# A change to a kernel

A Trainium2 kernel in raw Bass. Each change is traced through the code before it is run; then its result is given, and at the end why.

## The kernel

This version passes the check below. Parts that the changes do not touch are left out, as marked.

~~~python
from contextlib import ExitStack
import numpy as np
import concourse.bass as bass
from concourse import mybir
P = 128
F32 = mybir.dt.float32
U32 = mybir.dt.uint32
I32 = mybir.dt.int32
BF16 = mybir.dt.bfloat16
ALU = mybir.AluOpType
ACT = mybir.ActivationFunctionType
LOG_EXP = "natural_log_exp_and_others"
SILU = "silu_and_others"
AX = mybir.AxisListType.X
D = 64
C = 64
HID = 128
LOW = 16
PAIRS = 2
R = 4
E = 8
FF = 512
FB = FF // P
ROWS = 256
XW = HID + 2
NORM_EPS = 1e-6
LN_EPS = 1e-5
GATE_NORMALIZER = 16.0
C_IDENT, C_MASK, C_TRI, C_IOTA = 0, 128, 192, 320
C_EPS_HEAD, C_EPS_LN, C_BASE = 328, 329, 330
C_ONES = C_BASE + 8
C_GOAL = C_ONES + 8
C_PAD = C_GOAL + 8
# ... lines 34 to 40 stand in the diff
C_RW = C_GN + 1
C_RB = C_RW + E
C_HALF = C_RB + E
C_LEAST = C_HALF + 2
C_END = C_LEAST + E
def build(nc, x, wq, wk, wv, wo, wg, wgate, wup, wdown, consts, out):
    S, L, _ = x.shape
    NC = L // C
    NT = L // P
    T = S * L
    CAP = T + ROWS
    TILES = 2 * T // ROWS + E - 1 + LAST_LEAST
    TC = T // P // TJ
    ctx = ExitStack()
    with ctx:
        def sb(name, shape, dt=F32):
            return ctx.enter_context(nc.sbuf_tensor(name, shape, dt))
        def ps(name, shape):
            return ctx.enter_context(nc.psum_tensor(name, shape, F32))
        def sem(name):
            return ctx.enter_context(nc.semaphore(name))
        xs_dram = nc.dram_tensor("expert_rows", (E * CAP + ROWS, XW), F32).ap()
        ys_dram = nc.dram_tensor("expert_out", (2 * T + ROWS, HID), F32).ap()
        x1_dram = nc.dram_tensor("after_attention", (T, HID), F32).ap()
        cst = sb("cst", [P, C_END])
        wq_sb = sb("wq_sb", [P, PAIRS, R, P])
        wk_sb = sb("wk_sb", [P, PAIRS, P])
        wv_sb = sb("wv_sb", [P, 2 * PAIRS * D])
        wo_sb = sb("wo_sb", [P, PAIRS * R, HID])
# ... lines 70 to 74 left out
        wdown_sb = sb("wdown_sb", [P, E, FB, HID])
# ... lines 76 to 89 left out
        xa = sb("xa", [P, NT, HID])
        xr = sb("xr", [P, NT, HID])
        xn = sb("xn", [P, NT, HID])
        xnT = sb("xnT", [P, L])
        arena = sb("arena", [P, TC, TJ, HID])
        flat = arena[:].rearrange("p n j h -> p (n j h)")
# ... lines 96 to 119 left out
        an = sb("an", [P, NT, HID])
        x1 = sb("x1", [P, NT, HID])
# ... lines 122 to 128 left out
        both = sb("both", [P, NT, E], BF16)
        place = sb("place", [P, NT, E])
        base = sb("base", [P, E])
        placed = sb("placed", [P, 2, NT, E])
        rowf = sb("rowf", [P, 2, NT])
        rowi = sb("rowi", [P, 2, NT], U32)
        last_rowi = sb("last_rowi", [P, 2, NT], U32)
        diff = sb("diff", [P, NT])
        ediff = sb("ediff", [P, NT])
        den = sb("den", [P, NT])
        gts = sb("gts", [P, 2, NT])
        goal = sb("goal", [P, 2, NT])
        later = sb("later", [P, 2, NT])
        cnt = sb("cnt", [P, E])
        cnt_i = sb("cnt_i", [P, E], I32)
        til_i = sb("til_i", [P, E], I32)
        til = sb("til", [P, E])
        cum = sb("cum", [P, E])
        cum_i = sb("cum_i", [P, E], U32)
        end_i = sb("end_i", [P, E], U32)
        xt = sb("xt", [P, 2, XW])
        tail_next = sb("tail_next", [P, 2, 2])
        tail = sb("tail", [P, 2, 2])
        xtT = sb("xtT", [P, ROWS])
        y = sb("y", [P, 2, HID])
        sil = kJ[:].rearrange("p n j -> p (n j)").rearrange("p (f n) -> p f n", f=FB)
        hT = vJ[:].rearrange("p n a j -> p (n a j)")[:, 0:FB * ROWS].rearrange("p (f n) -> p f n", f=FB)
        tst = sb("tst", [P, 2, TJ, 6])
# ... lines 157 to 164 stand in the diff
        ya = pieces(qT[:].rearrange("p a n r c -> p (a n r c)"), kT[:].rearrange("p n a j -> p (n a j)"),
                    aT[:].rearrange("p n a j -> p (n a j)"), S_mid[:].rearrange("p n a j -> p (n a j)"))
        yb = pieces(wgate_sb[:].rearrange("p e f -> p (e f)"), wup_sb[:].rearrange("p e f -> p (e f)"))
        pS = ps("pA", [P, 2, PAIRS * R * C])
        pA = [pS[:, n, :].rearrange("p (a c) -> p a c", a=PAIRS) for n in range(2)]
        pR = ps("pO", [P, 2, 4 * P])
        pO = [pR[:, n, :].rearrange("p (k v) -> p k v", v=P) for n in range(2)]
        pJ = [ps(f"pJ{n}", [P, 512]) for n in range(2)]
        pT = ps("pT", [P, 512])
# ... lines 174 to 179 stand in the diff
        key_bank = [pO[0][:].rearrange("p k v -> p (k v)"), pO[1][:].rearrange("p k v -> p (k v)")]
        UPTO = [4, NC - 1]
        merge_bank = [pW[:, 0:HID], pJ[0][:, 0:HID], pW[:, 0:HID], pW[:, 0:HID]]
        def gate_bank(j, p):
            return pO[p][:].rearrange("p k v -> p (k v)") if at_start(j) else pJ[0][:]
        def state_turn(n):
            c = n // 2 - 1 if n % 2 == 0 and n >= 2 else None
            return c
        block = ctx.enter_context(nc.Block())
        tail_ready = sem("tail_ready")
        goal_ready = sem("goal_ready")
        copied = sem("copied")
        last_copied = sem("last_copied")
        tail_next_ready = sem("tail_next_ready")
        tail_kept = sem("tail_kept")
        y_free = sem("y_free")
# ... lines 196 to 206 stand in the diff
        kv_in = sem("kv_in")
        q_in = sem("q_in")
        rest_in = sem("rest_in")
        nbg2_made = sem("nbg2_made")
        scan_made = sem("scan_made")
        blank_made = sem("blank_made")
        own_ready = sem("own_ready")
        zeros_made = sem("zeros_made")
        const_made = sem("const_made")
        xa_in = sem("xa_in")
        xr_in = sem("xr_in")
        x1_out = sem("x1_out")
        xn_stat = sem("xn_stat")
        xn_rstd = sem("xn_rstd")
        xn_lnv = sem("xn_lnv")
        xn_ready = sem("xn_ready")
        xnT_psum = sem("xnT_psum")
        xnT_ready = sem("xnT_ready")
        w12_psum = sem("w12_psum")
        w12_ready = sem("w12_ready")
        z_psum = sem("z_psum")
        absz_ready = sem("absz_ready")
        relz_ready = sem("relz_ready")
        ez_ready = sem("ez_ready")
        lz_ready = sem("lz_ready")
        gate_ready = sem("gate_ready")
        run_ready = sem("run_ready")
# ... lines 234 to 295 left out
        tail_in = sem("tail_in")
# ... lines 297 to 308 left out
        c_lnv = sem("c_lnv")
        c_rstd = sem("c_rstd")
        c_norm = sem("c_norm")
        c_res = sem("c_res")
# ... lines 313 to 318 left out
        def settle(eng):
            eng.sem_inc(settled, 1)
# ... lines 321 to 324 left out
        def wide(ap, *shape):
            return ap.to_broadcast(list(shape))
# ... lines 327 to 329 left out
        BIG = [(wgate_sb, wgate), (wup_sb, wup), (wdown_sb, wdown)]
        ysum = ys_dram[0:2 * T].rearrange("(k p n m) h -> k n p (m h)", k=2, p=P, m=TJ)
        @block.sync
        def _(sp):
# ... lines 334 to 342 left out
            for dst, src in BIG:
                sp.dma_start(dst[:], src).then_inc(tail_in, 16)
            def sequence(i, ahead, last=False):
# ... lines 346 to 352 left out
                if last:
# ... lines 354 to 356 left out
                    for e in range(E):
                        first = sp.value_load(end_i[0:1, e:e + 1], min_val=e * CAP, max_val=e * CAP + T - L)
                        sp.dma_start(xs_dram[bass.ds(first, PAD_ROWS * P)].rearrange("(p a) h -> p a h", p=P),
# ... lines 360 to 375 left out
            def load_rows(first):
                sp.dma_start(xt[:], xs_dram[bass.ds(first, ROWS)].rearrange("(t p) h -> p t h", p=P))\
                  .then_inc(xt_in, 16)
            def load_tile(e, t):
                sp.wait_ge(xt_psum, FIRST + t)
                settle(sp)
                sp.wait_ge(tail_next_ready, FIRST + t)
                settle(sp)
                if e == 0:
                    load_rows(t * ROWS)
                else:
                    load_rows(nc.s_assert_within(
                        (t - ends[e - 1]) * ROWS + e * CAP, min_val=e * CAP, max_val=(e + 1) * CAP - ROWS,
                        skip_runtime_bounds_check_because="tile t of expert e lies in its own rows"))
            for e in range(E):
                with sp.Fori(0 if e == 0 else ends[e - 1], ends[e]) as t:
                    load_tile(e, t)
            total = ends[E - 1]
            sp.wait_ge(xt_psum, FIRST + total)
            settle(sp)
            sp.wait_ge(tail_next_ready, FIRST + total)
            settle(sp)
            load_rows(E * CAP)
            sp.wait_ge(xt_in, total * 16 + 16)
            settle(sp)
            ob = out.rearrange("s l h -> (s l) h").rearrange("(p n m) h -> n p (m h)", p=P, m=TJ)
            sp.wait_ge(y_out, total * 32)
            settle(sp)
# ... lines 404 to 413 stand in the diff
        def _(pe):
            mm, tr = nc.tensor.matmul, nc.tensor.transpose
            def norm_transposes(j, routed=False):
                pe.wait_ge(xn_ready, j * NT + NT)
                if routed:
                    pe.wait_ge(an_ready, (j - 1) * NT)
                for t in range(NT):
                    last = tr(pW[:, t * P:(t + 1) * P], xn[:, t, :], ident)
                last.then_inc(xnT_psum, 1)
            def gate_weights():
                mm(pT[:, 0:PAIRS * P], wg_sb[:, 0:P], wg_sb[:, P:P + PAIRS * P], start=True, stop=True)\
                    .then_inc(w12_psum, 1)
            def gate_logits(j, p):
                if p == 0:
                    pe.wait_ge(xnT_ready, j + 1)
                elif not at_start(j):
                    pe.wait_ge(relz_ready, j * 2 + 1)
                mm(gate_bank(j, p), w12_sb[:, p, :], xnT[:], start=True, stop=True).then_inc(z_psum, 1)
            def project_keys(j, routed=False):
                if not at_start(j):
                    pe.wait_ge(relz_ready, j * 2 + 2)
                if not at_start(j):
                    pe.wait_ge(an_ready, j * NT - 2)
                for p in range(PAIRS):
                    if p == 1 and routed:
                        pe.wait_ge(base_ready, FIRST + j - 1)
# ... lines 440 to 465 left out
            def state_updates(j):
# ... lines 467 to 469 left out
                for c in range(NC - 1):
                    for p in range(PAIRS):
                        for h in range(2):
                            rows = slice(p * C, p * C + C)
# ... lines 474 to 476 left out
            def scores(i, c):
# ... lines 478 to 482 left out
                for n in (c, c + 1):
                    for p in range(PAIRS):
                        for h in range(2):
                            rows = slice(h * D, h * D + D)
# ... lines 487 to 552 left out
            def router_transposes(i, n, rows, tiles=WHOLE):
                pe.wait_ge(x1n_ready, FIRST + i * NT + tiles[-1] + 1)
                for t in tiles:
                    last = tr(pJ[1][:, t * P:(t + 1) * P], rows[:, 0, t, 0:HID], ident)
# ... lines 557 to 603 left out
                key_transposes(i + 1)
                merge_heads(i, NT - 1, True)
                state_updates(i + 1)
                project_queries(i + 1)
            turn(0, False)
            with pe.Fori(1, S - 1) as i:
                turn(i, True)
            chunks(S - 1, False, True)
            pe.wait_ge(base_ready, FIRST + S - 1)
            router_transposes(S - 1, S - 1, last_rows, HALVES[0])
            out_transposes(S - 1, NC - 1)
            logits(S - 1, HALVES[0])
            merge_heads(S - 1, NT - 1, False)
            ranks(S - 1, HALVES[0])
            pe.wait_ge(base_ready, FIRST + S)
            router_transposes(S - 1, S, last_rows, HALVES[1])
            logits(S, HALVES[1])
            ranks(S, HALVES[1])
            def rows_transposed(t):
                pe.wait_ge(xt_in, t * 16 + 16)
                for k in range(2):
                    last = tr(pT[:, k * P:(k + 1) * P], xt[:, k, 0:HID], ident)
                last.then_inc(xt_psum, 1)
            pe.wait_ge(tail_in, 16 * len(BIG))
            pe.wait_ge(counts_ready, 1)
            bank = [pA[0][:].rearrange("p a c -> p (a c)"), pA[1][:].rearrange("p a c -> p (a c)"),
                    pJ[0][:], pJ[1][:]]
# ... lines 631 to 636 stand in the diff
                    for f in range(FB):
                        pe.wait_ge(h_ready, FIRST + t * FB)
                        mm(bank[f][:, 0:ROWS], wgate_sb[:, e, f * P:(f + 1) * P], xtT[:], start=True, stop=True)
                        mm(bank[f][:, ROWS:2 * ROWS], wup_sb[:, e, f * P:(f + 1) * P], xtT[:],
                           start=True, stop=True).then_inc(up_psum, 1)
                    rows_transposed(t + 1)
                    pe.wait_ge(y_ready, FIRST + t * 2)
                    for f in range(FB):
                        pe.wait_ge(h_ready, FIRST + t * FB + f + 1)
                        for k in range(2):
                            last = mm(ybank[k], hT[:, f, k * P:(k + 1) * P], wdown_sb[:, e, f, :],
                                      start=(f == 0), stop=(f == FB - 1))
                    last.then_inc(y_psum, 1)
            halves = [slice(0, W // 2), slice(W // 2, W)]
            def lower_experts(n):
                pe.wait_ge(a_in[n], 16)
                if n == 0:
                    pe.wait_ge(h_ready, FIRST + ends[E - 1] * FB)
                elif n == 2:
                    pe.wait_ge(xt_ready, ends[E - 1] + 1)
# ... lines 657 to 664 stand in the diff
                pe.wait_ge(b_in[n], 16)
                for half in range(2):
                    mm(eight[n % DEEP * 2 + half], ident, yb[n][:, halves[half]], start=False, stop=True)\
                        .then_inc(c_sum, 1)
            for n in range(DEEP):
                lower_experts(n)
            for n in range(DEEP):
                upper_experts(n)
            for n in range(DEEP, TC):
                lower_experts(n)
                upper_experts(n)
        @block.scalar
        def _(act):
            a = nc.scalar.activation
            def eps(col):
                return cst[:, col:col + 1]
            def norm_rstd(j):
                act.wait_ge(xn_stat, j * 2 * NT + 2 * NT)
                a(lnv[:, 0, :], mv[:, 0, :, 1], ACT.Ln, bias=eps(C_EPS_LN)).then_inc(xn_lnv, 1)
                act.wait_ge(xn_lnv, j + 1)
                a(rstd[:, 0, :], lnv[:, 0, :], ACT.Exp, scale=-0.5).then_inc(xn_rstd, 1)
            def norm_T(j):
                act.wait_ge(xnT_psum, j + 1)
                a(xnT[:], pW[:], ACT.Copy).then_inc(xnT_ready, 1)
            def gates(j, p):
                gate_abs(j, p)
                gate_relu(j, p)
            def gate_abs(j, p):
# ... lines 693 to 695 left out
                a(absz[:, p, :], gate_bank(j, p), ACT.Abs, bias=bg2_sb[:, p:p + 1]).then_inc(absz_ready, 1)
            def gate_relu(j, p):
                a(relz[:, p, :], gate_bank(j, p), ACT.Relu, scale=-1.0, bias=nbg2_sb[:, p:p + 1])\
# ... lines 699 to 702 left out
            def gate_exp(j, p):
                act.wait_ge(absz_ready, j * 2 + p + 1)
                a(absz[:, p, :], absz[:, p, :], ACT.Exp, scale=-1.0).then_inc(ez_ready, 1)
            def gate_log(j, p):
                act.wait_ge(ez_ready, j * 2 + p + 1)
                a(absz[:, p, :], absz[:, p, :], ACT.Ln, bias=1.0).then_inc(lz_ready, 1)
# ... lines 709 to 711 left out
            def key_decays(j, p):
                act.wait_ge(rel_ready, j * 2 + p + 1)
                a(shrink[:, p, :], rel[:, p, :], ACT.Exp, scale=1.0 / GATE_NORMALIZER).then_inc(decay_ready, 1)
            def query_decays(j, p):
                a(grow[:, p, :], rel[:, p, :], ACT.Exp, scale=-1.0 / GATE_NORMALIZER).then_inc(decay_ready, 1)
            def steps_of(j):
                act.wait_ge(steplog_ready, j + 1)
                a(step[:, :, 0:NC - 1], step_log[:, :, 0:NC - 1], ACT.Exp,
                  scale=-1.0 / GATE_NORMALIZER).then_inc(step_ready, 1)
            def values(j, groups=range(NT // 2)):
                for g in groups:
                    act.wait_ge(v_psum, j * 2 + g + 1)
                    tiles = vJ[:, 4 * g:4 * g + 4, :, :].rearrange("p (t o) q d -> p t o q d", o=2)
                    for odd in range(2):
                        came = slice(odd * C, odd * C + C)
                        for p in range(PAIRS):
                            goes = slice(p * C, p * C + C)
                            a(tiles[goes, :, odd, :, p * D:p * D + D],
                              pA[g][came, :, :].rearrange("p t (q h d) -> p t q h d", h=2, d=D)[:, :, p, :, :],
                              ACT.Copy).then_inc(v_ready, 1)
# ... lines 732 to 735 left out
            def head_scale(i, c):
                act.wait_ge(ss_ready, i * NC + c + 1)
                a(lnss[:, c % 2, :], ss[:, c % 2, :], ACT.Ln, scale=1.0 / D, bias=eps(C_EPS_HEAD))\
                    .then_inc(lnss_ready, 1)
                act.wait_ge(lnss_ready, i * NC + c + 1)
                a(rs[:, c % 2, :], lnss[:, c % 2, :], ACT.Exp, scale=-0.5).then_inc(rs_ready, 1)
            def out_T(i, c):
                act.wait_ge(ot_psum, i * NC + c + 1)
                a(oT[:, (c // 2) % 2, :, c % 2, :], pT[:].rearrange("p (b c) -> p b c", c=C), ACT.Copy,
                  scale=gn_sb[:, 0:1]).then_inc(ot_ready, 1)
            def merged_rstd(i, t):
                act.wait_ge(w_stat, (i * NT + t) * 2 + 2)
                a(lnv[:, 1, t:t + 1], mv[:, 1, t, 1:2], ACT.Ln, bias=eps(C_EPS_LN)).then_inc(w_lnv, 1)
                act.wait_ge(w_lnv, i * NT + t + 1)
                a(rstd[:, 1, t:t + 1], lnv[:, 1, t:t + 1], ACT.Exp, scale=-0.5).then_inc(w_rstd, 1)
# ... lines 751 to 787 left out
            def router_rstd(i, n, tiles=WHOLE):
                part = slice(tiles[0], tiles[-1] + 1)
                act.wait_ge(r_aggr, i * NT + tiles[-1] + 1)
                a(lnv[:, 2, part], mv[:, 2, part, 1], ACT.Ln, bias=eps(C_EPS_LN)).then_inc(r_lnv, 1)
                act.wait_ge(r_lnv, n + 1)
                a(rstd[:, 2, part], lnv[:, 2, part], ACT.Exp, scale=-0.5).then_inc(r_rstd, 1)
            def router_T(n, tiles=WHOLE):
                act.wait_ge(x1nT_psum, n + 1)
                a(x1nT[:, tiles[0]:tiles[-1] + 1, :].rearrange("p t j -> p (t j)"),
                  pJ[1][:, tiles[0] * P:(tiles[-1] + 1) * P], ACT.Copy).then_inc(x1nT_ready, 1)
            def router_exp(n, tiles=WHOLE):
                part = slice(tiles[0], tiles[-1] + 1)
                act.wait_ge(diff_ready, n + 1)
                a(ediff[:, part], diff[:, part], ACT.Exp).then_inc(ediff_ready, 1)
            def copy_last_rows(tiles):
                part = slice(tiles[0], tiles[-1] + 1)
                act.wait_ge(x1n_ready, FIRST + (S - 1) * NT + tiles[-1] + 1)
                a(last_rows[:, 1, part, 0:HID], last_rows[:, 0, part, 0:HID], ACT.Copy).then_inc(last_copied, 1)
# ... lines 806 to 848 left out
            a(xtT[:], pT[:, 0:ROWS], ACT.Copy).then_inc(xt_ready, 1)
            def tile(t, fetch=None):
                for f in range(FB):
                    act.wait_ge(up_psum, t * FB + f + 1)
                    act.wait_ge(h_ready, FIRST + t * FB)
                    a(sil[:, f, :], bank[f][:, 0:ROWS], ACT.Silu).then_inc(silu_ready, 1)
                act.wait_ge(xt_psum, FIRST + t + 2)
                a(xtT[:], pT[:, 0:ROWS], ACT.Copy).then_inc(xt_ready, 1)
                if fetch is not None:
                    fetch()
                act.wait_ge(y_psum, FIRST + t + 1)
                act.wait_ge(y_free, FIRST + t)
                act.wait_ge(tail_kept, FIRST + t + 1)
                for k in range(2):
                    a(y[:, k, :], pO[k][:, 0, :], ACT.Copy, scale=tail[:, k, 0:1]).then_inc(y_ready, 1)
            x1b = x1_dram.rearrange("(p n j) h -> n p j h", p=P, j=TJ)
            act.wait_ge(x1_out, FIRST + 16 * S)
            def after_attention(n):
                act.dma_start(arena[:, n, :, :], x1b[n]).then_inc(x1_back, 16)
            def lower_rows(u):
                for n in range(u * NT, u * NT + NT):
                    act.dma_start(ya[n], ysum[0, n]).then_inc(a_in[n], 16)
            for n in range(TC):
                tile(n, lambda n=n: after_attention(n))
            lower = act.value_load(cum_i[0:1, E - 2:E - 1], min_val=T // ROWS, max_val=TILES - LAST_LEAST)
            with act.Fori(TC, lower) as t:
                tile(t)
            tile(lower)
            for u in range(1, LAST_LEAST):
                tile(lower + u, lambda u=u: lower_rows(u - 1))
            with act.Fori(lower + LAST_LEAST, total) as t:
                tile(t)
            act.preload_act_table_set(LOG_EXP)
            def row_rstd(n):
                act.wait_ge(c_stat, (n + 1) * 2 * TJ)
# ... lines 884 to 900 stand in the diff
            def norm_stats(j):
                dve.wait_ge(xa_in, j * 16 + 16)
                if not at_start(j):
                    dve.wait_ge(xn_ready, j * NT)
                for t in range(NT):
                    v.bn_stats(st[:, 0, t, :], xa[:, t, :]).then_inc(xn_stat, 1)
                dve.wait_ge(xn_stat, j * 2 * NT + NT)
                settle(dve)
                for t in range(NT):
                    v.bn_aggr(mv[:, 0, t, :], st[:, 0, t, :]).then_inc(xn_stat, 1)
            def gate_scan(j, p):
                dve.wait_ge(gate_ready, j * 2 + p + 1)
                v.tensor_tensor_scan(run[:, p, :], in_chunk[:], relz[:, p, :], 0.0, ALU.mult, ALU.add)\
                    .then_inc(run_ready, 1)
            def gate_steps(j):
                dve.wait_ge(rel_ready, j * 2 + 2)
                mid = C // 2 - 1
                rn = run[:].rearrange("p a (n c) -> p a n c", c=C)
                ln = rel[:].rearrange("p a (n c) -> p a n c", c=C)
                v.tensor_tensor(step_log[:, :, 0:NC - 1], ln[:, :, 0:NC - 1, C - 1], rn[:, :, 1:NC, mid], ALU.add)\
                    .then_inc(steplog_ready, 1)
            def keys(j):
                for p in range(PAIRS):
                    dve.wait_ge(decay_ready, j * 4 + 2 * p + 1)
                    dve.wait_ge(k_psum, j * 2 + p + 1)
                    v.scalar_tensor_tensor(
                        out=kT[:, :, p, :], in0=pJ[p][:].rearrange("p (n c) -> p n c", c=C), scalar=0.0,
                        in1=shrink[:, p, :].rearrange("p (n c) -> p n c", c=C),
                        op0=ALU.max, op1=ALU.mult).then_inc(k_ready, 1)
# ... lines 930 to 935 left out
            def query(j, b):
                dve.wait_ge(decay_ready, j * 4 + 4)
                dve.wait_ge(q_psum, j * 8 + b + 1)
                v.scalar_tensor_tensor(
                    out=qT[:, b // R, :, b % R, :], in0=four[b % 4].rearrange("p (n c) -> p n c", c=C),
                    scalar=0.0, in1=grow[:, b // R, :].rearrange("p (n c) -> p n c", c=C),
                    op0=ALU.max, op1=ALU.mult).then_inc(q_ready, 1)
            def state(j, c):
# ... lines 944 to 948 left out
                else:
                    dve.wait_ge(raw_ready, j * (NC - 1) + c)
                    for p in range(PAIRS):
                        ins = v.scalar_tensor_tensor(
                            out=S_raw[:, c, p, :], in0=S_raw[:, c - 1, p, :],
                            scalar=step[:, p, c - 1:c], in1=came[:, p, :], op0=ALU.mult, op1=ALU.add)
# ... lines 955 to 969 left out
            def mask(i, c):
                dve.wait_ge(a_psum, i * (NC // 2) + c // 2 + 1)
                half = slice(c % 2 * R * C, (c % 2 + 1) * R * C)
                v.tensor_tensor(
                    aT[:, c % 2, :, :].rearrange("p h (r c) -> p h r c", c=C),
                    pS[:, :, half].rearrange("p h (r c) -> p h r c", c=C),
                    wide(causal.unsqueeze(1).unsqueeze(1), P, 2, R, C), ALU.mult).then_inc(a_ready, 1)
            def head_norm(i, c, last=False):
                dve.wait_ge(sq_ready, i * NC + c + 1)
                v.tensor_reduce(ss[:, c % 2, :], sq[:, c % 2, :].rearrange("p (n d) -> p n d", d=D), AX, ALU.add)\
# ... lines 980 to 985 left out
                v.tensor_tensor(
                    on[:, c % 2, :, :].rearrange("p k (h d) -> p (k h) d", d=D),
                    pO[c % 2][:].rearrange("p k (h d) -> p (k h) d", d=D),
                    wide(rs[:, c % 2, :].unsqueeze(2), P, 8, D), ALU.mult).then_inc(on_ready, 1)
# ... lines 990 to 999 left out
            def merged_apply(i, t):
                dve.wait_ge(w_rstd, i * NT + t + 1)
                dve.wait_ge(x1_ready, FIRST + i * NT)
                v.tensor_scalar(an[:, t, :], merge_bank[t], mv[:, 1, t, 0:1], rstd[:, 1, t:t + 1],
                                ALU.subtract, ALU.mult).then_inc(an_ready, 1)
# ... lines 1005 to 1048 left out
            def last_residual(t):
# ... lines 1050 to 1054 left out
                v.tensor_tensor(x1[:, t, :], an[:, t, :], xr[:, t, :], ALU.add).then_inc(x1_ready, 1)
            def last_norm(n, tiles):
                dve.wait_ge(r_rstd, n + 1)
                for t in tiles:
                    v.tensor_scalar(last_rows[:, 0, t, 0:HID], x1[:, t, :], mv[:, 2, t, 0:1], rstd[:, 2, t:t + 1],
                                    ALU.subtract, ALU.mult).then_inc(x1n_ready, 1)
            def choose(i, n, tiles=WHOLE):
                part = slice(tiles[0], tiles[-1] + 1)
                m = len(tiles)
                dve.wait_ge(logit_psum, n + 1)
                v.tensor_tensor(logit[:, part, :],
                                pJ[1][:, tiles[0] * E:(tiles[-1] + 1) * E].rearrange("p (t e) -> p t e", e=E),
                                wide(rb_sb.unsqueeze(1), P, m, E), ALU.add).then_inc(logit_ready, 1)
# ... lines 1068 to 1075 left out
                v.tensor_tensor(diff[:, part], top[:, part, 1], top[:, part, 0], ALU.subtract).then_inc(diff_ready, 1)
# ... lines 1077 to 1079 left out
                for k in range(2):
                    v.tensor_tensor(pick[:, k, part, :], wide(iota8.unsqueeze(1), P, m, E),
                                    wide(top_f[:, part, k:k + 1], P, m, E), ALU.is_equal).then_inc(pick_ready, 1)
                dve.wait_ge(pick_ready, n * 2 + 2)
                v.tensor_tensor(both[:, part, :], pick[:, 0, part, :], pick[:, 1, part, :], ALU.add)\
# ... lines 1085 to 1088 left out
            def weigh(n, rows, tiles=WHOLE):
                part = slice(tiles[0], tiles[-1] + 1)
                dve.wait_ge(ediff_ready, n + 1)
                v.tensor_scalar(den[:, part], ediff[:, part], 1.0, None, ALU.add).then_inc(den_ready, 1)
# ... lines 1093 to 1095 left out
                v.tensor_tensor(gts[:, 1, part], gts[:, 0, part], ediff[:, part], ALU.mult).then_inc(g2_ready, 1)
                dve.wait_ge(later_ready, n * 2 + 2)
                v.scalar_tensor_tensor(out=rows.bitcast(U32)[:, :, part, HID + 1], in0=later[:, :, part],
                                       scalar=float(T), in1=goal[:, :, part], op0=ALU.mult, op1=ALU.add)\
                    .then_inc(tail_ready, 1)
                dve.wait_ge(g2_ready, n + 1)
                v.tensor_copy(rows[:, :, part, HID], gts[:, :, part]).then_inc(tail_ready, 1)
            def next_goals(n):
                dve.wait_ge(tail_ready, n * 2 + 2)
                v.tensor_scalar(goal[:], goal[:], float(L), None, ALU.add).then_inc(goal_ready, 1)
            def places(n, rows_at, tiles=WHOLE):
                part = slice(tiles[0], tiles[-1] + 1)
# ... lines 1108 to 1110 left out
                v.tensor_tensor(place[:, part, :],
                                pJ[1][:, tiles[0] * E:(tiles[-1] + 1) * E].rearrange("p (t e) -> p t e", e=E),
                                wide(base[:].unsqueeze(1), P, m, E), ALU.add).then_inc(place_ready, 1)
                dve.wait_ge(place_ready, n + 1)
                v.tensor_tensor(base[:], base[:], pJ[1][:, NT * E:(NT + 1) * E], ALU.add).then_inc(base_ready, 1)
                v.tensor_tensor(placed[:, :, part, :], pick[:, :, part, :],
                                wide(place[:, part, :].unsqueeze(1), P, 2, m, E), ALU.mult).then_inc(placed_ready, 1)
                dve.wait_ge(placed_ready, n + 1)
                v.tensor_reduce(rowf[:, :, part], placed[:, :, part, :], AX, ALU.add).then_inc(rowf_ready, 1)
# ... lines 1120 to 1123 left out
            v.tensor_scalar(nbg2_sb[:], bg2_sb, -1.0, None, ALU.mult).then_inc(nbg2_made, 1)
            dve.wait_ge(xn_rstd, 1)
            for t in range(NT):
                v.tensor_scalar(xn[:, t, :], xa[:, t, :], mv[:, 0, t, 0:1], rstd[:, 0, t:t + 1],
                                ALU.subtract, ALU.mult).then_inc(xn_ready, 1)
# ... lines 1129 to 1135 left out
            v.tensor_copy(zeros[:].bitcast(U32)[:, :, HID + 1], cst[:, C_PAD:C_PAD + PAD_ROWS]).then_inc(const_made, 1)
            dve.wait_ge(scan_made, 2)
            mid = C // 2 - 1
            for p in range(PAIRS):
                dve.wait_ge(lz_ready, p + 1)
                dve.wait_ge(relz_ready, p + 1)
                v.tensor_tensor(relz[:, p, :], relz[:, p, :], absz[:, p, :], ALU.add).then_inc(gate_ready, 1)
# ... lines 1143 to 1145 left out
                v.tensor_tensor(rel[:, p, :].rearrange("p (n c) -> p n c", c=C), r3,
                                wide(r3[:, :, mid:mid + 1], P, NC, C), ALU.subtract).then_inc(rel_ready, 1)
# ... lines 1148 to 1157 left out
            turn(0, False)
            with dve.Fori(1, S - 1) as i:
                turn(i, True)
            chunks(S - 1, False, True)
            choose(S - 1, S - 1, HALVES[0])
            merged_stats(S - 1, NT - 1)
            places(S - 1, last_rowi, HALVES[0])
            merged_apply(S - 1, NT - 1)
            last_residual(NT - 1)
            router_stats(S - 1, HALVES[1])
            weigh(S - 1, last_rows, HALVES[0])
            last_norm(S, HALVES[1])
            choose(S - 1, S, HALVES[1])
            weigh(S, last_rows, HALVES[1])
            places(S, last_rowi, HALVES[1])
            steps = [0]
            def link(ins):
                steps[0] += 1
                ins.then_inc(dve_step, 1)
                dve.wait_ge(dve_step, steps[0])
            dve.wait_ge(base_ready, FIRST + S + 1)
            link(v.tensor_tensor(cnt[:], base[:], cst[:, C_BASE:C_BASE + E], ALU.subtract))
            link(v.tensor_scalar(cnt[:], cnt[:], float(ROWS - 1), None, ALU.add))
            link(v.tensor_copy(cnt_i[:], cnt[:]))
            link(v.tensor_scalar(til_i[:], cnt_i[:], ROWS.bit_length() - 1, None, ALU.arith_shift_right))
            link(v.tensor_copy(til[:], til_i[:]))
            link(v.tensor_tensor(til[:], til[:], cst[:, C_LEAST:C_LEAST + E], ALU.max))
# ... lines 1185 to 1190 stand in the diff
            bank = [pA[0][:].rearrange("p a c -> p (a c)"), pA[1][:].rearrange("p a c -> p (a c)"),
                    pJ[0][:], pJ[1][:]]
            with dve.Fori(0, total) as t:
                for f in range(FB):
                    dve.wait_ge(silu_ready, t * FB + f + 1)
                    if f == 0:
                        dve.wait_ge(y_psum, FIRST + t)
                    v.tensor_tensor(hT[:, f, :], bank[f][:, ROWS:2 * ROWS], sil[:, f, :], ALU.mult)\
                        .then_inc(h_ready, 1)
                dve.wait_ge(y_free, FIRST + t)
                dve.wait_ge(tail_next_ready, FIRST + t + 1)
                v.tensor_copy(tail[:].bitcast(U32), tail_next[:].bitcast(U32)).then_inc(tail_kept, 1)
                dve.wait_ge(tail_kept, FIRST + t + 1)
                dve.wait_ge(xt_in, t * 16 + 32)
                v.tensor_copy(tail_next[:].bitcast(U32), xt[:, :, HID:XW].bitcast(U32)).then_inc(tail_next_ready, 1)
            def row_stats(n):
                for half in range(2):
                    dve.wait_ge(c_sum, 2 * n + half + 1)
                    for j in range(half * NT, half * NT + NT):
# ... lines 1210 to 1238 stand in the diff
            def norm_apply(j):
                pool.wait_ge(xn_rstd, j + 1)
                settle(pool)
                if not at_start(j):
                    pool.wait_ge(xnT_psum, j)
                    settle(pool)
                for t in range(NT):
                    g.tensor_scalar(xn[:, t, :], xa[:, t, :], mv[:, 0, t, 0:1], rstd[:, 0, t:t + 1],
                                    ALU.subtract, ALU.mult).then_inc(xn_ready, 1)
            def gate_sum(j, p):
                pool.wait_ge(lz_ready, j * 2 + p + 1)
                settle(pool)
                pool.wait_ge(relz_ready, j * 2 + p + 1)
                settle(pool)
                g.tensor_tensor(relz[:, p, :], relz[:, p, :], absz[:, p, :], ALU.add).then_inc(gate_ready, 1)
            def gate_relative(j, p):
                pool.wait_ge(run_ready, j * 2 + p + 1)
                settle(pool)
                if not at_start(j):
                    pool.wait_ge(decay_ready, j * 4 - 2 + 2 * p)
                    settle(pool)
                mid = C // 2 - 1
                r3 = run[:, p, :].rearrange("p (n c) -> p n c", c=C)
                g.tensor_tensor(rel[:, p, :].rearrange("p (n c) -> p n c", c=C), r3,
                                wide(r3[:, :, mid:mid + 1], P, NC, C), ALU.subtract).then_inc(rel_ready, 1)
            def router_norm(i):
                pool.wait_ge(r_rstd, i + 1)
                settle(pool)
                for t in range(NT):
                    g.tensor_scalar(x1n[:, 0, t, 0:HID], x1[:, t, :], mv[:, 2, t, 0:1], rstd[:, 2, t:t + 1],
                                    ALU.subtract, ALU.mult).then_inc(x1n_ready, 1)
            def mids(j, merging=None, after={}):
                pool.wait_ge(step_ready, j + 1)
                settle(pool)
                g.tensor_tensor(own_step[:, :, 0:NC - 1, :], wide(step[:, :, 0:NC - 1].unsqueeze(3), P, PAIRS, NC - 1, 2),
                                wide(own_half.unsqueeze(1).unsqueeze(1), P, PAIRS, NC - 1, 2), ALU.mult)\
# ... lines 1275 to 1277 left out
                for c in range(NC - 1):
                    pool.wait_ge(raw_ready, j * (NC - 1) + c + 1)
                    settle(pool)
                    g.tensor_tensor(S_mid[:, c + 1, :, :].rearrange("p a (h v) -> p a h v", h=2),
                                    wide(S_raw[:, c, :, :].unsqueeze(2), P, PAIRS, 2, D),
                                    wide(own_step[:, :, c, :].unsqueeze(3), P, PAIRS, 2, D), ALU.mult)\
# ... lines 1284 to 1288 left out
            def residual(i, t):
# ... lines 1290 to 1298 left out
                g.tensor_tensor(x1[:, t, :], an[:, t, :], xr[:, t, :], ALU.add).then_inc(x1_ready, 1)
            def copy_rows(i):
                pool.wait_ge(x1n_ready, FIRST + i * NT + NT)
                settle(pool)
                g.tensor_copy(x1n[:, 1, :, 0:HID], x1n[:, 0, :, 0:HID]).then_inc(copied, 1)
# ... lines 1304 to 1365 left out
            turn(0, False, True)
            mids(1, 0)
            def turn_and_mids(i):
                turn(i, True, True)
                mids(i + 1, i, {2: (2, 0), 3: (2, 1), 4: (3, 0), 5: (3, 1)})
            turn_and_mids(1)
            with pool.Fori(2, S - 1) as i:
                turn_and_mids(i)
            turn(S - 1, True, False)
            for t in range(NT):
                for k in range(2):
                    if t > 0:
                        pool.wait_ge(late[k], t * 16)
                        settle(pool)
                    scatter(t, k, late[k])
            pool.wait_ge(pad_out, 16 * (E + 1))
            for n, tiles in enumerate(HALVES):
                scatter_last(n, tiles)
            pool.wait_ge(counts_ready, 1)
            total = pool.value_load(cum_i[0:1, E - 1:E], min_val=E, max_val=TILES)
            with pool.Fori(0, total) as t:
                pool.wait_ge(y_ready, FIRST + t * 2 + 2)
                settle(pool)
                for k in range(2):
                    g.indirect_dma_start(
                        out=ys_dram, in_=y[:, k, :], in_offset=None,
                        out_offset=bass.IndirectOffsetOnAxis(ap=tail[:, k, 1:2].bitcast(U32), axis=0))\
# ... lines 1393 to 1426 stand in the diff
    g = {n.removeprefix("L0_"): np.asarray(a) for n, a in inputs.items()}
    x = np.ascontiguousarray(g["attn_hidden_states"])
    cap = x.shape[0] * x.shape[1] + ROWS
    c = np.zeros((P, C_END), np.float32)
    c[:, C_IDENT:C_IDENT + P] = np.eye(P)
    c[:, C_MASK:C_MASK + C] = np.tile(np.triu(np.ones((C, C))), (2, 1))
    c[:, C_TRI:C_TRI + P] = np.triu(np.ones((P, P)), 1)
    c[:, C_IOTA:C_IOTA + E] = np.arange(E)
    c[:, C_EPS_HEAD] = D * NORM_EPS
    c[:, C_EPS_LN] = LN_EPS
    c[:, C_BASE:C_BASE + E] = np.arange(E) * cap
    c[:, C_ONES:C_ONES + E] = 1
    tokens = x.shape[0] * x.shape[1]
    c[:, C_GOAL:C_GOAL + 8] = np.arange(P)[:, None] + np.tile(np.arange(4) * P, 2)
    c[:, C_PAD:C_PAD + PAD_ROWS] = 2 * tokens + np.arange(P * PAD_ROWS).reshape(P, PAD_ROWS) % ROWS
    c[:, C_BG:C_BG + PAIRS] = g["attn_bg2"].reshape(PAIRS, P).T
    c[:, C_GN] = np.concatenate([g["attn_g_norm_weight"]] * 2)
    c[:, C_RW:C_RW + E] = g["ffn_router_w"].T
    c[:, C_HALF:C_HALF + 2] = np.repeat(np.eye(2), D, axis=0)
    c[:, C_LEAST:C_LEAST + E] = [1] * (E - 1) + [LAST_LEAST]
    c[:, C_RB:C_RB + E] = g["ffn_router_b"].reshape(1, E)
    arrays = {
        "x": x,
        "wq": g["attn_Wq"].reshape(HID, PAIRS, 2, R, D).transpose(0, 1, 3, 2, 4).reshape(HID, PAIRS, R, P),
        "wk": g["attn_Wk"].reshape(HID, PAIRS, P),
        "wv": g["attn_Wv"],
        "wo": g["attn_Wo"].reshape(PAIRS, 2, R, D, HID).transpose(1, 3, 0, 2, 4).reshape(P, PAIRS * R, HID),
# ... lines 1454 to 1456 left out
        "wdown": g["ffn_down_w"].reshape(E, HID, FB, P).transpose(3, 0, 2, 1),
# ... lines 1458 to 1466 left out
~~~

## The check

Each version is built for the chip and then run in the instruction-level simulator with its race detector on. The run must end, and the outputs must be finite and agree with the reference within bounds. A version can fail by a data race, a semaphore race, a deadlock, NaN or inf, wrong values, a read of memory that it has not written, or a refusal by the build. The simulator fills memory that was never written with NaN and refuses most reads of bytes that still belong to an earlier tile.

## Change 1, to the kernel above

~~~diff
--- before.py
+++ after.py
@@ -34,7 +34,7 @@
 PAD_ROWS = 6
 TJ = 8
 DEEP = 4
-ACT_TILES = 6
+ACT_TILES = [6, 7, 6, 7, 6, 7, 6, 3]
 LAST_LEAST = 3
 C_BG = C_PAD + PAD_ROWS
 C_GN = C_BG + PAIRS
@@ -157,8 +157,7 @@
         tmv = sb("tmv", [P, DEEP, TJ, 2])
         tln = sb("tln", [P, 2, TJ])
         trs = sb("trs", [P, DEEP, TJ])
-        tmr = sb("tmr", [P, 2, TJ])
-        toff = sb("toff", [P, DEEP, TJ])
+        down_sum = sb("down_sum", [P, E * FB])
         W = TJ * HID
         def pieces(*homes):
             return [home[:, k * W:(k + 1) * W] for home in homes for k in range(home.shape[1] // W)]
@@ -174,6 +173,12 @@
         pW = ps("pW", [P, 512])
         eight = [pA[0][:].rearrange("p a c -> p (a c)"), pA[1][:].rearrange("p a c -> p (a c)"), pJ[0][:], pJ[1][:],
                  pW[:], pT[:], pO[0][:].rearrange("p k v -> p (k v)"), pO[1][:].rearrange("p k v -> p (k v)")]
+        def by_act(n):
+            return sum(ACT_TILES[:n])
+        def added(n):
+            return -(-ACT_TILES[n] // NT)
+        def by_dve(n):
+            return n * TJ - by_act(n)
         def sum_of(n, j):
             return eight[n % DEEP * 2 + j // NT][:, j % NT * HID:(j % NT + 1) * HID]
         four = [pA[0][:].rearrange("p a c -> p (a c)"), pA[1][:].rearrange("p a c -> p (a c)"), pJ[0][:], pJ[1][:]]
@@ -196,11 +201,10 @@
         a_in = [sem(f"a_in{n}") for n in range(TC)]
         b_in = [sem(f"b_in{n}") for n in range(TC)]
         later_ready = sem("later_ready")
-        c_mr = sem("c_mr")
-        c_last = sem("c_last")
+        down_summed = sem("down_summed")
         c_norm_v = sem("c_norm_v")
         x1_back = sem("x1_back")
-        c_off = sem("c_off")
+        down_centred = sem("down_centred")
         settled = sem("settled")
         vJ_zero = sem("vJ_zero")
         first_in = sem("first_in")
@@ -404,10 +408,8 @@
             for n in range(TC):
                 sp.dma_start(yb[n], ysum[1, n]).then_inc(b_in[n], 16)
             for n in range(TC):
-                if n < TC - 1:
-                    sp.wait_ge(c_res, 2 * n + 2)
-                else:
-                    sp.wait_ge(c_last, 2)
+                sp.wait_ge(c_res, sum(added(m) for m in range(n + 1)))
+                sp.wait_ge(c_norm_v, by_dve(n + 1))
                 sp.dma_start(ob[n], ya[n]).then_inc(c_out, 16)
             sp.wait_ge(c_out, TC * 16)
         @block.tensor
@@ -631,6 +633,7 @@
             ybank = [pO[0][:, 0, :], pO[1][:, 0, :]]
             ends = [pe.value_load(cum_i[0:1, e:e + 1], min_val=e + 1, max_val=TILES) for e in range(E)]
             rows_transposed(0)
+            pe.wait_ge(down_centred, 1)
             for e in range(E):
                 with pe.Fori(0 if e == 0 else ends[e - 1], ends[e]) as t:
                     pe.wait_ge(xt_ready, t + 1)
@@ -657,8 +660,8 @@
                 elif n == 3:
                     pe.wait_ge(y_ready, FIRST + ends[E - 1] * 2)
                 elif n >= DEEP:
-                    pe.wait_ge(c_norm, (n - DEEP + 1) * ACT_TILES)
-                    pe.wait_ge(c_norm_v, (n - DEEP + 1) * (TJ - ACT_TILES))
+                    pe.wait_ge(c_norm, by_act(n - DEEP + 1))
+                    pe.wait_ge(c_norm_v, by_dve(n - DEEP + 1))
                 for half in range(2):
                     mm(eight[n % DEEP * 2 + half], ident, ya[n][:, halves[half]], start=True, stop=False)
             def upper_experts(n):
@@ -884,17 +887,16 @@
                 a(tln[:, n % 2, :], tmv[:, n % DEEP, :, 1], ACT.Ln, bias=eps(C_EPS_LN)).then_inc(c_lnv, 1)
                 act.wait_ge(c_lnv, n + 1)
                 if n >= DEEP:
-                    act.wait_ge(c_norm_v, (n - DEEP + 1) * (TJ - ACT_TILES))
+                    act.wait_ge(c_norm_v, by_dve(n - DEEP + 1))
                 a(trs[:, n % DEEP, :], tln[:, n % 2, :], ACT.Exp, scale=-0.5).then_inc(c_rstd, 1)
             row_rstd(0)
             for n in range(TC):
                 if n + 1 < TC:
                     row_rstd(n + 1)
-                act.wait_ge(c_off, n + 1)
-                for j in (*range(NT, ACT_TILES), *range(NT)):
+                act.wait_ge(c_rstd, n + 1)
+                for j in (*range(NT, ACT_TILES[n]), *range(min(NT, ACT_TILES[n]))):
                     a(ya[n][:, j * HID:(j + 1) * HID], sum_of(n, j),
-                      ACT.Identity, scale=trs[:, n % DEEP, j:j + 1], bias=toff[:, n % DEEP, j:j + 1])\
-                        .then_inc(c_norm, 1)
+                      ACT.Copy, scale=trs[:, n % DEEP, j:j + 1]).then_inc(c_norm, 1)
         @block.vector
         def _(dve):
             v = nc.vector
@@ -1185,6 +1187,13 @@
             link(v.tensor_tensor_scan(cum[:], ones_row, til[:], 0.0, ALU.mult, ALU.add))
             v.tensor_copy(cum_i[:], cum[:]).then_inc(counts_ready, 1)
             dve.wait_ge(counts_ready, 1)
+            down = wdown_sb[:].rearrange("p e f h -> p (e f) h")
+            dve.wait_ge(tail_in, 16 * len(BIG))
+            v.tensor_reduce(down_sum[:], down, AX, ALU.add).then_inc(down_summed, 1)
+            dve.wait_ge(down_summed, 1)
+            v.scalar_tensor_tensor(
+                out=down, in0=wide(down_sum[:].unsqueeze(2), P, E * FB, HID), scalar=-1.0 / HID,
+                in1=down, op0=ALU.mult, op1=ALU.add).then_inc(down_centred, 1)
             dve.wait_ge(xt_in, 16)
             v.tensor_copy(tail_next[:].bitcast(U32), xt[:, :, HID:XW].bitcast(U32)).then_inc(tail_next_ready, 1)
             total = dve.value_load(cum_i[0:1, E - 1:E], min_val=E, max_val=TILES)
@@ -1210,29 +1219,26 @@
                         v.bn_stats(tst[:, n % 2, j, :], sum_of(n, j)).then_inc(c_stat, 1)
                 dve.wait_ge(c_stat, n * 2 * TJ + TJ)
                 if n >= DEEP:
-                    dve.wait_ge(c_off, n - DEEP + 1)
+                    dve.wait_ge(c_lnv, n - DEEP + 1)
                 for j in range(TJ):
                     v.bn_aggr(tmv[:, n % DEEP, j, :], tst[:, n % 2, j, :]).then_inc(c_stat, 1)
             def normalise(n):
                 dve.wait_ge(c_rstd, n + 1)
-                dve.wait_ge(c_norm, n * ACT_TILES + ACT_TILES - NT)
-                for j in range(ACT_TILES, TJ):
-                    v.tensor_scalar(ya[n][:, j * HID:(j + 1) * HID], sum_of(n, j), tmv[:, n % DEEP, j, 0:1],
-                                    trs[:, n % DEEP, j:j + 1], ALU.subtract, ALU.mult).then_inc(c_norm_v, 1)
+                if ACT_TILES[n] > NT:
+                    dve.wait_ge(c_norm, by_act(n) + ACT_TILES[n] - NT)
+                for j in (*range(max(NT, ACT_TILES[n]), TJ), *range(ACT_TILES[n], NT)):
+                    if j < NT:
+                        dve.wait_ge(c_norm, by_act(n + 1))
+                    v.scalar_tensor_tensor(
+                        out=ya[n][:, j * HID:(j + 1) * HID], in0=sum_of(n, j), scalar=trs[:, n % DEEP, j:j + 1],
+                        in1=arena[:, n, j, :], op0=ALU.mult, op1=ALU.add).then_inc(c_norm_v, 1)
             row_stats(0)
             row_stats(1)
+            dve.wait_ge(x1_back, 16 * TC)
             for n in range(TC):
                 if n + 2 < TC:
                     row_stats(n + 2)
                 normalise(n)
-            n = TC - 1
-            dve.wait_ge(x1_back, 16 * TC)
-            rest = arena[:, n, :, :].rearrange("p j h -> p (j h)")
-            for half in (1, 0):
-                cols = slice(half * W // 2, half * W // 2 + W // 2)
-                dve.wait_ge(c_norm, n * ACT_TILES + (ACT_TILES - NT if half else ACT_TILES))
-                dve.wait_ge(c_norm_v, (n + 1) * (TJ - ACT_TILES))
-                v.tensor_tensor(ya[n][:, cols], ya[n][:, cols], rest[:, cols], ALU.add).then_inc(c_last, 1)
         @block.gpsimd
         def _(pool):
             g = nc.gpsimd
@@ -1393,34 +1399,19 @@
                         .then_inc(y_out, 16)
                 pool.wait_ge(y_out, t * 32 + 32)
                 pool.sem_inc(y_free, 1)
-            def offsets(n):
-                pool.wait_ge(c_rstd, n + 1)
-                settle(pool)
-                if n >= DEEP:
-                    pool.wait_ge(c_norm, (n - DEEP + 1) * ACT_TILES)
+            pool.wait_ge(x1_back, 16 * TC)
+            settle(pool)
+            for n in range(TC):
+                done = by_act(n)
+                for first in reversed(range(0, ACT_TILES[n], NT)):
+                    end = min(first + NT, ACT_TILES[n])
+                    cols = slice(first * HID, end * HID)
+                    done += end - first
+                    pool.wait_ge(c_norm, done)
                     settle(pool)
-                g.tensor_tensor(tmr[:, n % 2, :], tmv[:, n % DEEP, :, 0], trs[:, n % DEEP, :], ALU.mult)\
-                    .then_inc(c_mr, 1)
-                pool.wait_ge(c_mr, n + 1)
-                settle(pool)
-                g.tensor_scalar(toff[:, n % DEEP, :], tmr[:, n % 2, :], -1.0, None, ALU.mult).then_inc(c_off, 1)
-            def residuals(n):
-                for half in (1, 0):
-                    cols = slice(half * W // 2, half * W // 2 + W // 2)
-                    pool.wait_ge(c_norm, n * ACT_TILES + (ACT_TILES - NT if half else ACT_TILES))
-                    settle(pool)
-                    if half == 1:
-                        pool.wait_ge(c_norm_v, (n + 1) * (TJ - ACT_TILES))
-                        settle(pool)
                     g.tensor_tensor(ya[n][:, cols], ya[n][:, cols],
                                     arena[:, n, :, :].rearrange("p j h -> p (j h)")[:, cols], ALU.add)\
                         .then_inc(c_res, 1)
-            pool.wait_ge(x1_back, 16 * TC)
-            settle(pool)
-            offsets(0)
-            for n in range(TC - 1):
-                offsets(n + 1)
-                residuals(n)
 def kernel(**inputs):
     import concourse.bacc as _bacc
     from concourse.bass_utils import run_bass_kernel_spmd as _run
~~~

### Trace

1. The hunks in order.
- `ACT_TILES` becomes a list of 8.
- `tmr` and `toff` go; `down_sum` [P, 32] arrives.
- Helpers `by_act`, `added`, `by_dve`.
- Semaphores `c_mr`, `c_last`, `c_off` go; `down_summed`, `down_centred` arrive.
- SP store of `ya[n]` waits on `c_res` and `c_norm_v`.
- PE waits on `down_centred`; its reuse of `eight` waits on the new counts.
- ACT waits on `c_rstd` and writes `ya` by Copy with scale `trs`, no bias.
- DVE centres `wdown_sb` in place.
- DVE `row_stats` waits on `c_lnv`; `normalise` adds `arena`; `x1_back` moves up; the last-chunk add goes.
- Pool loses `offsets`; its adds cover ACT's tiles only.

2. Counts. The list and `eight` imply TC = 8, NT = 4.
- by_act(0..8) = 0, 6, 13, 19, 26, 32, 39, 45, 48.
- by_dve(0..8) = 0, 2, 3, 5, 6, 8, 9, 11, 16.
- added = 2 for n = 0..6 and 1 for n = 7, total 15.
- Tiles j 0-3 lie in bank `eight[n%4*2]` (low), j 4-7 in the next (high).

3. Is dropping the mean correct? `y[row,h]` is the gate times Σ hT·wdown[...,h]. The last axis of `down` is HID, so after `down - down_sum/HID` each weight row sums to zero over h, and so does every `y` row and `ya+yb`. The variance from `bn_stats` is unchanged, and `trs * sum` equals the old normalised value up to fp32 rounding. No bias term enters `y` in the printed lines.

4. The centring, its ordering and operands.
- DVE waits `tail_in >= 48`, all three BIG loads, before reading `wdown_sb`.
- `down_summed >= 1` stands between the reduce and its reader. The Trainium skill, "VectorE: DVE Perf Modes", warns that a same-engine read-after-write needs such a semaphore.
- The reduce maps [P,32,128] to [P,32], fp32 in SBUF. The broadcast idiom `wide(...unsqueeze(2))` gives [P,32,128]. Both inputs start at partition 0, and `out` equals `in1` exactly.
- PE waits `down_centred >= 1` ahead of the expert loop, its only printed reader of `wdown_sb`.
- A cycle? DVE needs only `counts_ready` and `tail_in` to reach the increment. PE issues `rows_transposed(0)` first, needing `xt_in`; SP's `load_tile(0,0)` waits `tail_next_ready >= FIRST`, no later DVE work. No cycle forms.

5. ACT, n = 0: j = 4, 5, 0, 1, 2, 3, taking `c_norm` 1..6. n = 1: j = 4, 5, 6, 0..3, taking 7..13. n = 7: `range(4,3)` is empty, j = 0, 1, 2, taking 46..48. `act.wait_ge(c_rstd, n + 1)` orders its own `trs` write before the scale read; n + 2 increments were issued, so it is met. Copy with a pointer scale in SBUF, a PSUM input and no bias is the form of `out_T`; the fp32 output goes to SBUF. Writes into `ya[n]` follow PE's read of it through `c_sum`, `c_stat`, `c_lnv`, `c_rstd`.

6. Do ACT and DVE meet in a bank? The Trainium skill, "PSUM — Partial Sum Buffer", counts read against read as a collision.
- ACT reads chunk n only after `c_stat >= (n+1)*16`, so the `bn_stats` of n are complete.
- n = 0: DVE waits `c_norm >= 0+6-4 = 2`, ACT's last high-bank read, then reads j = 6, 7 in the high bank while ACT is in the low bank.
- n = 1: wait 6+3 = 9, then j = 7.
- n = 7: no first wait; j = 4..7 lie in `eight[7]`, which ACT does not touch for n = 7 (ACT uses `eight[6]`). ACT's reads for n = 3 in that bank preceded PE's refill by `c_norm >= 26`. For j = 3, DVE waits `c_norm >= by_act(8) = 48`, all of ACT's low-bank reads.
- `row_stats(n+2)` uses banks (n+2)%4, apart from the chunks ACT still holds; the n−2 users were cleared by PE's wait.
Each bank has one reader at a time.

7. PE reuse. n = 4 waits `c_norm >= 6`, `c_norm_v >= 2`, all of chunk 0. n = 7 waits 26 and 6, all of chunk 3. Each semaphore has a single incrementing engine, and the thresholds fall on chunk boundaries.

8. `tmv` slot reuse. Its only reader is now the Ln in `row_rstd`. `row_stats(4)` waits `c_lnv >= 1`, that Ln for chunk 0, before `bn_aggr` rewrites slot 0. The old readers of the mean are gone.

9. `trs` slot reuse. `row_rstd(4)` rewrites slot 0, read by DVE in `normalise(0)` and by ACT's Copies of chunk 0. DVE is covered by `c_norm_v >= by_dve(1) = 2`. ACT's own reads: `row_rstd(4)` waits `c_stat >= 80`, which follows `c_sum` for chunk 4, which follows PE's `c_norm >= 6`. That chain closes it. `tln` handling is unchanged apart from the removed `c_off` wait: Ln of n+2 overwrites the slot Exp n read, and `c_rstd >= n+1` now sits between them.

10. Removed waits. `c_off`, `c_mr`, `c_last` have no remaining printed use. `x1_back >= 128` now precedes DVE's first `arena` read; ACT issues those 8 DMAs in the expert tiles, well before, and 128 is the full count. Pool keeps the same wait.

11. Pool adds. n = 0: first = 4, end 6, done 2, columns of j 4, 5; then first = 0, done 6, j 0..3. n = 1: done 9 (j 4..6), then 13. n = 7: first = 0, end 3, done 48, j 0..2. These match ACT's order in step 5. DVE writes j 6, 7 (n = 0), j 7 (n = 1), j 3..7 (n = 7), disjoint from Pool's columns, and adds `arena` itself. Every tile receives its residual exactly once.

12. SP store. n = 0 waits `c_res >= 2`, `c_norm_v >= 2`; n = 7 waits 15 and 16, the totals. Could Pool's increments arrive out of order? All come from Pool's own adds, whose queue is strict FIFO; each increments once on completion, and the thresholds are chunk-aligned.

13. Deadlock in the tail. DVE order: stats 0, 1, 2, norm 0, stats 3, norm 1, stats 4. Stats 4 needs PE chunk 4, which needs `c_norm_v >= 2` from norm 0, already issued. ACT at n = 3 runs `row_rstd(4)`, needing stats 4 and `c_norm_v >= 2`; norm 1 needs `c_norm >= 9`, from ACT n = 1 after `row_rstd(2)`. At the end, `row_rstd(7)` needs stats 7 (issued before norm 5) and `c_norm_v >= 6`. Norm 7 waits for 48, which ACT reaches unaided. All waits are reachable.

14. Space. `down_sum` adds 128 B, `tmr` and `toff` free 64 + 128 B. One semaphore fewer. The DVE `scalar_tensor_tensor` in `normalise` has one PSUM input, a pointer scalar and one SBUF input, which is legal.

15. Weighing. No printed line shows a race, a miscount or a wrong value. The riskiest new access is DVE's read of j = 3 in `eight[6]` for n = 7, closed by `dve.wait_ge(c_norm, by_act(n + 1))`. Next is the in-place rewrite of `wdown_sb`, closed by `pe.wait_ge(down_centred, 1)`. The residual risk is a build objection to the 4096-element centring pair. The version is expected to pass.

Verdict before the run: it passes the check (chance of passing: 85 in 100).

### Result

The version passed the check. It also gave the right result on a Trainium2 chip.

## Why change 1 passed

A near version failed with a data race:

~~~text
PsumBankConflict: PSUM bank conflict (core 0): DVE READ(pA) and the earlier Activation READ(pA) both use PSUM bank 1, partitions 0-31, and nothing orders them: the earlier instruction is Activation instruction #1599 and engine DVE is only synchronized with Activation instructions through #1591.
Prior Instruction I-3108 : ACT Activation out=[dt.float32@qT_set+640:[[4096, 128], [1, 128]]] in=[dt.float32@pA_set+640:[[1024, 128], [1, 128]], 0, dt.float32@trs_set+5:[[32, 128], [1, 1]], 0] func=ActivationFunctionType.Copy  update:S[c_norm]++1
[cut]
~~~

From that version to this one:

~~~diff
--- before.py
+++ after.py
@@ -895,5 +895,5 @@
                     row_rstd(n + 1)
                 act.wait_ge(c_rstd, n + 1)
-                for j in range(ACT_TILES[n]):
+                for j in (*range(NT, ACT_TILES[n]), *range(min(NT, ACT_TILES[n]))):
                     a(ya[n][:, j * HID:(j + 1) * HID], sum_of(n, j),
                       ACT.Copy, scale=trs[:, n % DEEP, j:j + 1]).then_inc(c_norm, 1)
@@ -1225,5 +1225,9 @@
             def normalise(n):
                 dve.wait_ge(c_rstd, n + 1)
+                if ACT_TILES[n] > NT:
+                    dve.wait_ge(c_norm, by_act(n) + ACT_TILES[n] - NT)
                 for j in (*range(max(NT, ACT_TILES[n]), TJ), *range(ACT_TILES[n], NT)):
+                    if j < NT:
+                        dve.wait_ge(c_norm, by_act(n + 1))
                     v.scalar_tensor_tensor(
                         out=ya[n][:, j * HID:(j + 1) * HID], in0=sum_of(n, j), scalar=trs[:, n % DEEP, j:j + 1],
@@ -1399,8 +1403,10 @@
             settle(pool)
             for n in range(TC):
-                for first in range(0, ACT_TILES[n], NT):
+                done = by_act(n)
+                for first in reversed(range(0, ACT_TILES[n], NT)):
                     end = min(first + NT, ACT_TILES[n])
                     cols = slice(first * HID, end * HID)
-                    pool.wait_ge(c_norm, by_act(n) + end)
+                    done += end - first
+                    pool.wait_ge(c_norm, done)
                     settle(pool)
                     g.tensor_tensor(ya[n][:, cols], ya[n][:, cols],
~~~

The tightest spot is the final normalise, where ACT and DVE share a chunk's banks. `sum_of(n, j)` puts j 0-3 in one bank and j 4-7 in the next. For n = 0 ACT takes 6 tiles, so both engines read `pA` bank 1.

The near version ran ACT over `range(ACT_TILES[n])` and gave `normalise` only `dve.wait_ge(c_rstd, n + 1)`, which orders DVE after the Exp, not after the Copies. The message names I-3108, with `pA_set+640` (column 512 + 128) and `trs_set+5`: chunk 0, j = 5. The DVE read is likely j = 6.

The rule comes from the Trainium skill, "PSUM — Partial Sum Buffer": two engines on one bank and quadrant collide, read against read and at disjoint columns too, raising a collision error on trn2, with colliding reads mostly returning wrong data.

The passing version makes ACT read the high bank first, and `dve.wait_ge(c_norm, by_act(n) + ACT_TILES[n] - NT)` (2 for n = 0) holds DVE until those Copies finish. For n = 7, `dve.wait_ge(c_norm, by_act(n + 1))` = 48 guards j = 3 in the low bank; dropping that wait alone is not run. The kernel before the change was protected by the same order and `dve.wait_ge(c_norm, n * ACT_TILES + ACT_TILES - NT)`.

The trace in hindsight. Step 6 decided it: it walked the bank sharing for n = 0, 1 and 7, and its waits 2, 9 and 48 recount correctly. One clause of step 5 is false: for n = 7 no further `row_rstd` runs, so n + 1 = 8 increments of `c_rstd` were issued, not n + 2. The wait for 8 is still met.

Step 15 ranked j = 3 of chunk 7 as the riskiest access; the near version's conflict came at chunk 0 in bank 1, which step 6 closed with `c_norm >= 2`.

TC = 8 and NT = 4 in step 2 were inferred, since the shapes are not printed. Step 4's cycle check rested on the left-out `FIRST` and on left-out SP lines. The result settles the doubt about a build objection to the centring pair.

To carry over. When the split of PSUM tiles between ScalarE and VectorE changes per chunk, map each tile to its bank, and check that a semaphore count covers the other engine's last read of that bank, including chunks whose split falls below the bank boundary.
